# A change to a kernel

A Trainium2 kernel in raw Bass. Each change is traced through the code before it is run; then its result is given, and at the end why.

## The inputs

From the reference program:

~~~python
kernel_name = 'mk_macaron_d2_jaxref_r8_16f5ef'
~~~

The reference program's inputs, by name, type and shape:

~~~text
L0_attn_x: float32 [2, 2048, 128]
L0_attn_ln_w: float32 [128]
L0_attn_ln_b: float32 [128]
L0_attn_in_proj_w: float32 [772, 128]
L0_attn_conv_w: float32 [512, 4]
L0_attn_conv_b: float32 [512]
L0_attn_dt_bias: float32 [4]
L0_attn_A_log: float32 [4]
L0_attn_D: float32 [4]
L0_attn_norm_w: float32 [256]
L0_attn_out_proj_w: float32 [128, 256]
L0_ffn_weight: float32 [128, 128]
L0_ffn_gate_w: float32 [8, 128]
L0_ffn_lora_U: float32 [8, 16, 128]
L0_ffn_lora_V: float32 [8, 128, 16]
L1_attn_Wq: float32 [128, 128]
L1_attn_bq: float32 [128]
L1_attn_Wk: float32 [128, 128]
L1_attn_bk: float32 [128]
L1_attn_Wv: float32 [128, 128]
L1_attn_bv: float32 [128]
L1_attn_Wp: float32 [128, 128]
L1_attn_bp: float32 [128]
L1_ffn_gate_w: float32 [8, 128]
L1_ffn_experts_gate_up: float32 [8, 352, 128]
L1_ffn_experts_down: float32 [8, 128, 176]
L1_ffn_shared_gate_w: float32 [352, 128]
L1_ffn_shared_up_w: float32 [352, 128]
L1_ffn_shared_down_w: float32 [128, 352]
L1_ffn_shared_expert_gate_w: float32 [1, 128]
~~~

## The kernel

This version passes the check below. Parts that the changes do not touch are left out, as marked.

~~~python
from contextlib import ExitStack
from itertools import accumulate
import numpy as np
import concourse.bass as bass
import concourse.mybir as mybir
from concourse.alu_op_type import AluOpType as ALU
ACT = mybir.ActivationFunctionType
F32 = mybir.dt.float32
BF16 = mybir.dt.bfloat16
U32 = mybir.dt.uint32
I32 = mybir.dt.int32
AX = mybir.AxisListType
P = 128
BATCH, SEQ, DM = 2, 2048, 128
TILES_PER_BLOCK = 4
T4 = range(TILES_PER_BLOCK)
BT = TILES_PER_BLOCK * P
NBLK = BATCH * SEQ // BT
BLK_PER_BATCH = SEQ // BT
E0, RANK = 8, 16
UG = E0 * RANK + E0
HEADS, HDIM, DSTATE, DCONV = 4, 64, 128, 4
DINNER = HEADS * HDIM
XBC_CHUNKS = (DINNER + 2 * DSTATE) // P
CH_B, CH_C = DINNER // P, DINNER // P + 1
HALO = DCONV - 1
CHUNKS = 3
PRES, KEPT = 2, 6
FOLDED = [(2, 3), (2, 3)]
TAPPED = [tuple(c for c in range(XBC_CHUNKS) if c not in folded) for folded in FOLDED]
# ... lines 31 to 33 left out
IHALF = IEXP // 2
SCH = 3
SCW = -(-ISHARED // (2 * SCH)) * 2
GATES = E1 + 1
ROUNDS = 2
SIZES = (4, 4, 4, 2, 2)
GROUPS = range(len(SIZES))
START = [0, *accumulate(SIZES)]
GROUP_OF = [g for g in GROUPS for _ in range(SIZES[g])]
NT = [n * TILES_PER_BLOCK for n in SIZES]
MAXT = [(TOPK * n * P + E1 * (P - 1)) // P for n in NT]
PAIRS = [-(-n // 2) for n in MAXT]
PAIR0 = [0, *accumulate(PAIRS)]
PAIR_OF = [(g, t) for g in GROUPS for t in range(PAIRS[g])]
MOST_NT, MOST_T = max(NT), max(MAXT)
SXS = 6
FOURS0 = [0, *accumulate(TOPK * n for n in SIZES)]
SENT = DM + 2
EMPTY_ROWS = 15
SPARE = EMPTY_ROWS * P + 2
EMPTY_LOADS = [-(-n // EMPTY_ROWS) for n in MAXT]
AHEADS, ADIM = 16, 8
QKV = 3 * DM
VW = QKV + 1
ND = DM + AHEADS
FFN0_W = (P, DM, UG, DM)
PROJ_W = (XBC_CHUNKS * P, DINNER + HEADS, XBC_CHUNKS * DCONV, XBC_CHUNKS, 1, 1)
SCAN_W = (HEADS, HEADS, HEADS, DINNER // P, DINNER // P * DM, P, P)
# ... lines 62 to 67 stand in the diff
CHUNK_AT = [29.3, 29.3, 29.3, 29.3, 29.3, 29.3, 29.3, 29.3]
GAP = 4.9
TAP_STEP = -4.07
FOLD_AT = 35.0
FINISH_AT = [12.7, 12.7, 12.7, 12.7, 12.7, 12.7, 12.7, 12.7]
AGAIN = [3.26, 3.26, 3.26, 3.26, -3.7, 3.26, 3.26, 3.26]
GATED_AT = [25.2, 25.2, 25.2, 25.2, 25.2, 25.2, 25.2, 25.2]
SORTED_AT = [7.0, 7.0, 7.0, 7.0, 7.0]
PAIR_AT = [23.9, 23.9, 23.9, 23.9, 23.9]
PACE = 3.27
COMBINED_AT = [19.3, 19.3, 4.3, 4.3, 4.3]
KV_AT = [104.8, 147.8, 197.8, 141.8, 147.8, 135.8, 147.8, 150.8]
SECOND_AT = [176.0, 209.0, 208.0, 281.0, 431.0, 426.0, 545.0, 515.0]
GATED_AGAIN_AT = [37.0, 37.0, 37.0, 37.0, 47.0, 47.0, 47.0, 47.0]
TAPPED_BY = [sum(len(TAPPED[k // BLK_PER_BATCH]) for k in range(b)) for b in range(NBLK + 1)]
FOLDED_BY = [XBC_CHUNKS * b - n for b, n in enumerate(TAPPED_BY)]
CHUNK = [[t + at + GAP * j for j in T4] for t, at in zip(MAMBA, CHUNK_AT)]
FINISH = [t[3] + at for t, at in zip(CHUNK, FINISH_AT)]
FFN0 = sorted([(FIRST[b], 0, b) for b in range(NBLK)] + [(FINISH[b] + AGAIN[b], 1, b) for b in range(NBLK)])
SECOND = [175.7 + t for t in SECOND_AT]
GATED = [t + at for t, at in zip(FINISH + SECOND, GATED_AT + GATED_AGAIN_AT)]
SORTED = [GATED[START[g + 1] - 1] + SORTED_AT[g] for g in GROUPS]
SEND_AT = [150.0, 150.0, 150.0, 150.0, 150.0]
PAIR = [[SORTED[g] + PAIR_AT[g] + PACE * k for k in range(PAIRS[g])] for g in GROUPS]
COMBINED = [PAIR[g][-1] + COMBINED_AT[g] + 10.0 * (i - START[g]) for i, g in enumerate(GROUP_OF)]
KV = [COMBINED[b] + KV_AT[b] for b in range(4)] + [max(COMBINED[b] + KV_AT[b], SECOND[b - 4] + 16.0) for b in range(4, NBLK)]
FFN0_AT = {(again, b): i for i, (_, again, b) in enumerate(FFN0)}
SEMAPHORES = """
# ... lines 96 to 102 stand in the diff
sx0 sx1 sx2 sx3 sx4 sx5 e_tr e_xT e_gu e_silu e_h e_trh e_hT e_down e_y sent0 sent1 sent2 sent3 added c_add store
k_var k_rstd k_shift k_xn k_turn k_xT k_qkv k_bias k_sub k_exp k_k k_q k_ctx k_ctxsum k_cm
o_turn o_qT o_bias o_num o_div o_addq o_turn2 o_oT o_proj o_res
dve pool place
""".split()
WINDOW, COOLS, WARMS = 3.413, 0.57, 0.9
FILLED = 0.8
FILLER = 0.222
LATENCY, PE_LATENCY, TRANSFER, TABLE = 0.12, 0.25, 2.2, 1.3
ROWS, UNDER_WAY = 1.6, 4
LOADED = 200.0
class Signals:
    def __init__(self, sems):
        self.sems, self.times, self.step, self.began, self.now = sems, {n: [] for n in sems}, {}, 0.0, 0.0
        self.late, self.since, self.filled = LATENCY, 0.0, 0
    def up(self, name, by=1, late=None):
        self.step[name] = by
        self.times[name].append(self.now + (late or (self.late if by == 1 else TRANSFER)))
        return self.sems[name], by
    def when(self, name, value):
        if value < 1:
            return 0.0
        times, nth = self.times[name], -(-value // self.step.get(name, 1))
        return times[nth - 1] if nth <= len(times) else None
class Clock:
    def __init__(self):
        self.window, self.busy, self.speed = 0, 0.0, 0.5
    def run(self, begin, work):
# ... lines 131 to 146 left out
    def wait_ge(self, name, value):
        if value > self.seen.get(name, 0):
            self.seen[name] = value
            assert self.signals.when(name, value) is not None or name == "const", (name, value)
            self.engine.wait_ge(self.signals.sems[name], value)
class Bank:
    def __init__(self, tile):
        self.tile, self.freed = tile, ("const", 0)
class Two:
    def __init__(self, tile, banks):
        self.tile, self.banks = tile, banks
    def frees(self, name, value):
        for bank in self.banks:
# ... lines 160 to 163 left out
        self.banks = [Bank(psum[:, n, :]) for n in range(8)]
    def free(self, n, begin=0.0):
        freed = [self.signals.when(*k.freed) for k in self.banks]
# ... lines 167 to 175 left out
    def tile(self, *key):
        return self.held[key].tile
# ... lines 178 to 180 left out
        before = {}
# ... lines 182 to 211 left out
        self.piece, self.before, self.done = piece, before, -1
# ... lines 213 to 221 left out
        self.banks = [(1 if name == "bank" else 2, n) for name, n in needs if name in ("bank", "two")]
# ... lines 223 to 241 left out
def build(nc, d, out):
    with ExitStack() as ctx:
        def sb(name, shape, dt=F32):
            return ctx.enter_context(nc.sbuf_tensor(name, shape, dt))
        def ring(name, shape, n=2, dt=F32):
            return [sb(f"{name}{i}", shape, dt) for i in range(n)]
        def turned(tiles):
            return [t[:, :, :].rearrange("p j c -> p (j c)") for t in tiles]
        S = Signals({name: ctx.enter_context(nc.semaphore(name)) for name in SEMAPHORES})
# ... lines 251 to 260 left out
        ident, w0, ug0, v0 = views(w_ffn0, *FFN0_W)
# ... lines 262 to 265 left out
        dt_bias, a_log, d_skip, norm_w, out_w, tri_incl, tri_strict = views(w_scan, *SCAN_W)
        out_w = rows_of(out_w, DINNER // P)
        w_gates = sb("w_gates", [P, sum(GATES_W)])
        first_key, gate1, below, tile_start, slot_tile, place, spare, sg_w, su_w, sd_w = views(w_gates, *GATES_W)
        below, sd_w, place = rows_of(below, E1), rows_of(sd_w, SCH), rows_of(place, TOPK)
        w_attn = sb("w_attn", [P, sum(ATTN_W)])
        head_mask, qkv_w, qkv_b, p_w, p_b = views(w_attn, *ATTN_W)
        a_exp = sb("a_exp", [P, HEADS])
        gu_w = sb("gu_w", [P, E1 * 2 * IEXP])
        d_w = sb("d_w", [IHALF, E1 * 2 * DM])
        banks = Banks(ctx.enter_context(nc.psum_tensor("psum", [P, 8, 512], F32)), S)
        LNW = 4 * 6 + 4 * 2 + 4 + 4 + 4
        f0_ln = ring("f0_ln", [P, LNW])
        f0_xn = ring("f0_xn", [P, 4, DM])
        f0_xT = turned(f0_xn)
        f0_ex = ring("f0_ex", [P, 2, 2, E0])
        f0_gg = ring("f0_gg", [P, 2, 2, E0])
        f0_mx = ring("f0_mx", [P, 3, 2, 2])
        f0_tg = ring("f0_tg", [P, 4, DM])
        f0_tT = turned(f0_tg)
        m_ln = ring("m_ln", [P, LNW + 4 + 4 + 4 + 4])
        m_xh = ring("m_xh", [P, HALO + BT])
        m_xb = [t[:, HALO:].rearrange("p (j c) -> p j c", j=4) for t in m_xh]
        m_xT = [t[:, HALO:] for t in m_xh]
        m_halo = ring("m_halo", [P, XBC_CHUNKS, HALO])
        m_pre = ring("m_pre", [P, HALO + BT], PRES)
        m_cv = ring("m_cv", [P, XBC_CHUNKS, BT])
        m_g = ring("m_g", [P, 4, DINNER])
# ... lines 294 to 302 stand in the diff
        m_gT = [t[:, :, :].rearrange("p j c -> p (j c)").rearrange("p (c t) -> p c t", t=BT) for t in m_g]
        state = ring("state", [P, DINNER])
        state_q = sb("state_q", [P, DINNER])
        g_ln = ring("g_ln", [P, LNW])
        g_xn = ring("g_xn", [P, 4, SENT], KEPT)
        g_xT = ring("g_xT", [P, BT])
        g_g = ring("g_g", [P, 4, 4 * E1 + 4])
        g_s = ring("g_s", [P, 8, 4])
        s_sg = ring("s_sg", [P, SCH, BT])
        r_chosen = ring("r_chosen", [P, TOPK, MOST_NT * E1])
        r_score = ring("r_score", [P, MOST_NT])
        r_any = ring("r_any", [P, (MOST_NT + 1) * E1], dt=BF16)
        r_slot = ring("r_slot", [P, TOPK, MOST_NT], dt=U32)
        r_expert = ring("r_expert", [P, MOST_T], dt=I32)
        r_before = sb("r_before", [P, 2, (MOST_NT + 1) * E1], BF16)
        r_rank = sb("r_rank", [P, MOST_NT * E1])
        r_e = sb("r_e", [P, 4, E1])
        r_ee = sb("r_ee", [P, max(MOST_NT, E1, MOST_T) * E1])
        r_st = sb("r_st", [P, 3, max(TOPK * MOST_NT, MOST_T)])
        e_sx = ring("e_sx", [P, 2, SENT], SXS)
        e_xT = [t[:, :, 0:DM] for t in e_sx]
        e_h = ring("e_h", [P, 2 * 2 * P])
        e_hT = e_h
        e_y = ring("e_y", [P, 2, DM], 4)
        c_ys = sb("c_ys", [P, 2, TILES_PER_BLOCK, TOPK, DM])
        c_y = [c_ys[:, n, :, :, :] for n in range(2)]
        unused = c_ys[:, :, :, :, :].rearrange("p n j k c -> p (n j k c)")[:, 0:EMPTY_ROWS * SENT]
        k_ln = ring("k_ln", [P, LNW])
        k_xn = ring("k_xn", [P, 4, DM])
        k_xT = turned(k_xn)
        k_qkv = ring("k_qkv", [P, 4, VW])
        k_st = sb("k_st", [P, 3, 4 * 2 * AHEADS])
        a_q = ring("a_q", [P, 4, DM], BLK_PER_BATCH)
        a_ctx = ring("a_ctx", [P, DM + 1])
        a_cm = ring("a_cm", [P, DM + AHEADS])
        fold_w = {c: a_q[n] for n, c in enumerate(SCALED)}
        o_di = ring("o_di", [P, 2, 2, AHEADS])
# ... lines 340 to 344 left out
        carried = lambda k: k - -(-k // (SEQ // P))
# ... lines 346 to 348 left out
        def heads(ap, h=HEADS):
            return ap.rearrange("p (h c) -> p h c", h=h)
        def per_head(ap):
            return ap.unsqueeze(2).broadcast_to([P, HEADS, HDIM])
# ... lines 353 to 373 left out
        def kept(b):
            return list(enumerate(TAPPED[b // BLK_PER_BATCH], TAPPED_BY[b]))
        def left(b, n):
            return 0 if b % BLK_PER_BATCH == 0 else TAPPED_BY[b - 1] + n + 1
        def folded(b):
            return list(enumerate(FOLDED[b // BLK_PER_BATCH], FOLDED_BY[b]))
# ... lines 380 to 384 left out
        def tensor_program(e, on):
# ... lines 386 to 391 left out
            def transposes(bank, src, n=4, rows=P):
                for j in range(n):
                    last = e.transpose(bank.tile[0:rows, j * P:(j + 1) * P], src(j), ident[:, :])
# ... lines 395 to 436 left out
            def mamba(b):
                T, s, first = MAMBA[b], b % 2, b % BLK_PER_BATCH == 0
                xT, cv, dtt = m_xT[s], m_cv[s], m_dt[s]
                dt3 = dtt[:, :, :].rearrange("p k (j h) -> p k j h", h=HEADS)
# ... lines 441 to 447 left out
                for j in T4:
                    yield T + 9.5 + j * 0.6, 0.43, ("bank", 1), ("m_z", 4 * b + j), ("w_proj", 16), ("m_xT", b + 1), ("m_out", b - 1), ("m_gated", 4 * b - 4)
# ... lines 450 to 454 left out
                    e.matmul(bank.tile[:, 0:DINNER + HEADS], xT[:, j * P:(j + 1) * P], zdt_w[:, :],
                             start=True, stop=True).then_inc(*S.up("m_z"))
                    bank.freed = ("m_dtraw", 4 * b + j + 1)
                for n, (k, c) in enumerate(kept(b)):
                    yield T + 12.0 + TAP_STEP * n, 0.86, ("bank", 1), ("m_xbc", k), ("m_Y", 4 * b - 4), ("m_conv", k + 1 - PRES)
                    bank = banks.take(("m_xbc", k))
                    on.wait_ge(*bank.freed)
                    e.matmul(bank.tile[:, :], xbc_w[:, c * P:(c + 1) * P], xT[:, :],
                             start=True, stop=True).then_inc(*S.up("m_xbc"))
                    bank.freed = ("m_tap", k + 1)
                for n, (k, c) in enumerate(folded(b)):
                    yield T + FOLD_AT + 3.6 * n, 3.43, ("bank", 1), ("w_fold", len(SCALED)), ("m_fold", k), ("m_cvf", k - 1)
                    bank = banks.take(("m_fold", k))
                    on.wait_ge(*bank.freed)
                    keep_busy(bank)
                    on.wait_ge("w_fold", len(SCALED))
                    for tap in range(DCONV):
                        last = e.matmul(bank.tile[:, :], fold_w[c][:, tap, :], m_xh[s][:, tap:tap + BT],
                                        start=(tap == 0), stop=(tap == DCONV - 1))
                    last.then_inc(*S.up("m_fold"))
                    bank.freed = ("m_cvf", k + 1)
                yield T + 20.0, 0.66, ("bank", 1), ("m_y", 4 * b - 4), ("w_scan", 16), ("const", 3), ("m_dta", b + 1)
                bank = banks.take(("m_sums", b))
                on.wait_ge(*bank.freed)
                keep_busy(bank)
                on.wait_ge("w_scan", 16)
                on.wait_ge("const", 3)
                on.wait_ge("m_dta", b + 1)
                n = 4 * HEADS
                e.matmul(bank.tile[:, 0:n], tri_incl[:, :], dtt[:, 9, :], start=True, stop=True)
                e.matmul(bank.tile[:, n:2 * n], tri_strict[:, :], dtt[:, 9, :], start=True, stop=True)
                e.matmul(bank.tile[:, 2 * n:3 * n], ones[:, :], dtt[:, 9, :],
                         start=True, stop=True).then_inc(*S.up("m_sums"))
                bank.freed = ("m_exps", b + 1)
                yield None
            def chunk(b, j):
                s, first = b % 2, b % BLK_PER_BATCH == 0
                cv = m_cv[s]
# ... lines 493 to 500 stand in the diff
                on.wait_ge("m_cv", TAPPED_BY[b + 1] - (CH_C in TAPPED[b // BLK_PER_BATCH]))
                on.wait_ge("m_cvf", FOLDED_BY[b + 1] - (CH_C in FOLDED[b // BLK_PER_BATCH]))
                transposes(bank, lambda c: cv[:, c, tok], 3).then_inc(*S.up("m_tr"))
                bank.freed = ("m_xt", k + 1)
                bank = banks.take(("m_G", k))
                on.wait_ge(*bank.freed)
                on.wait_ge("m_cv", TAPPED_BY[b + 1])
                on.wait_ge("m_cvf", FOLDED_BY[b + 1])
                e.matmul(bank.tile[:, 0:P], cv[:, CH_B, tok], cv[:, CH_C, tok],
                         start=True, stop=True).then_inc(*S.up("m_G"))
# ... lines 511 to 519 stand in the diff
                on.wait_ge(*bank.freed)
                keep_busy(bank)
                on.wait_ge("m_xds", k + 1)
                e.matmul(bank.tile[:, 0:DINNER], ch[:, 2 * P:3 * P], ch[:, 6 * P:8 * P],
                         start=True, stop=True).then_inc(*S.up("m_S"))
                bank.freed = ("m_state", k + 1)
                yield (t + 4.5, 1.26, ("bank", 1), ("m_M", k + 1), ("m_xdt", k + 1),
                       ("m_state", 0 if first and j == 0 else k))
                bank = banks.take(("m_Y", k))
                on.wait_ge(*bank.freed)
                keep_busy(bank)
                if not (first and j == 0):
                    on.wait_ge("m_state", k)
                    e.matmul(bank.tile[:, DINNER:2 * DINNER], cv[:, CH_C, tok], state[(k + 1) % 2][:, :],
                             start=True, stop=True)
                on.wait_ge("m_M", k + 1)
                on.wait_ge("m_xdt", k + 1)
                for h in range(HEADS):
                    c = slice(h * HDIM, (h + 1) * HDIM)
                    last = e.matmul(bank.tile[:, c], m_et[k % 2][:, h, :],
                                    ch[:, 4 * P + h * HDIM:4 * P + (h + 1) * HDIM], start=True, stop=True)
                last.then_inc(*S.up("m_Y"))
                bank.freed = ("m_y", k + 1)
                yield None
            def finish(b):
                T, s = FINISH[b], b % 2
                for c in range(DINNER // P):
                    yield T + 0.5 * c, 0.43, ("bank", 1), ("m_gturn", 2 * b + c), ("m_gated", 4 * b + 4)
                    bank = banks.take(("m_gT", 2 * b + c))
                    on.wait_ge(*bank.freed)
                    keep_busy(bank)
                    on.wait_ge("m_gated", 4 * b + 4)
# ... lines 552 to 708 left out
            def attn_out(b):
# ... lines 710 to 717 left out
                bank.freed = ("o_qT", b + 1)
                yield T + 1.5, 0.96, ("two", 1), ("o_proj", b), ("o_qT", b + 1), ("k_cm", b // BLK_PER_BATCH + 1)
# ... lines 720 to 723 left out
                on.wait_ge("o_qT", b + 1)
                on.wait_ge("k_cm", b // BLK_PER_BATCH + 1)
                for j in T4:
                    last = e.matmul(two.banks[j // 2].tile[:, (j % 2) * ND:(j % 2 + 1) * ND], o_qT[:, j * P:(j + 1) * P],
# ... lines 728 to 736 left out
                bank.freed = ("o_oT", b + 1)
                yield T + 9.0, 0.88, ("bank", 1), ("o_oT", b + 1)
# ... lines 739 to 741 left out
                on.wait_ge("o_oT", b + 1)
                for j in T4:
                    last = e.matmul(bank.tile[:, j * P:(j + 1) * P], o_oT[:, j * P:(j + 1) * P], p_w[:, :],
# ... lines 745 to 753 left out
        def vector_program(e, on):
# ... lines 755 to 777 left out
            def ffn0(i):
# ... lines 779 to 794 left out
                wide = lambda ap: ap.unsqueeze(3).broadcast_to([P, 2, 2, E0])
# ... lines 796 to 808 left out
                for k in range(2):
                    last = e.tensor_tensor(f0_tg[s][:, 2 * k:2 * k + 2, :].rearrange("p j (e r) -> p j e r", r=RANK),
                                           ug[:, k, :, 0:E0 * RANK].rearrange("p j (e r) -> p j e r", r=RANK),
                                           gg[:, k, :, :].unsqueeze(3).broadcast_to([P, 2, E0, RANK]), ALU.mult)
# ... lines 813 to 818 left out
            def mamba(b):
                T, s, first, x = MAMBA[b], b % 2, b % BLK_PER_BATCH == 0, blk(b)
                dtt, cv, g, ex = m_dt[s], m_cv[s], m_g[s], m_ex[s]
                dt3 = dtt[:, :, :].rearrange("p k (j h) -> p k j h", h=HEADS)
                row = lambda k: dtt[:, k, :]
# ... lines 824 to 832 left out
                e.scalar_tensor_tensor(shifted, mv[:, :, 0].unsqueeze(1).broadcast_to([P, 2, 4]), -1.0, rstd, ALU.mult, ALU.mult)
                e.tensor_scalar(grown, rstd[:, 0, :], 1.0, None, ALU.add).then_inc(*S.up("m_shift"))
                for j in T4:
                    yield T + 11.0 + 0.6 * j, 0.16, ("m_dtraw", 4 * b + j), ("m_silu_z", 4 * b + j + 1), ("m_gated", 4 * b - 4), ("w_scan", 16)
                    on.wait_ge("w_scan", 16)
                    on.wait_ge("m_gated", 4 * b - 4)
                    on.wait_ge("m_silu_z", 4 * b + j + 1)
                    e.tensor_tensor(dt3[:, 0, j, :], banks.tile("m_z", 4 * b + j)[:, DINNER:DINNER + HEADS], dt_bias[:, :],
# ... lines 841 to 847 left out
                settled()
                own(e.reciprocal(row(4), row(3)))
                settled()
                own(e.scalar_tensor_tensor(row(5), row(2), ATANH[7], row(4), ALU.mult, ALU.mult))
                settled()
                own(e.scalar_tensor_tensor(row(6), row(5), 1.0 / ATANH[7] ** 2, row(5), ALU.mult, ALU.mult))
                settled()
                own(e.scalar_tensor_tensor(row(7), row(6), ATANH[6] / ATANH[7], row(6), ALU.add, ALU.mult))
                settled()
                for k in (5, 4, 3, 2, 1):
                    own(e.scalar_tensor_tensor(row(7), row(7), ATANH[k] / ATANH[7], row(6), ALU.add, ALU.mult))
                    settled()
                own(e.scalar_tensor_tensor(row(7), row(7), ATANH[0] / ATANH[7], row(5), ALU.add, ALU.mult))
                settled()
                own(e.scalar_tensor_tensor(row(8), row(0), 0.0, row(7), ALU.max, ALU.add))
                settled()
                on.wait_ge("a_exp", 1)
                e.scalar_tensor_tensor(dt3[:, 9, :, :], dt3[:, 8, :, :], -1.0, a_exp[:, :].unsqueeze(1).broadcast_to([P, 4, HEADS]),
                                       ALU.mult, ALU.mult).then_inc(*S.up("m_dta"))
                for n, (k, c) in enumerate(kept(b)):
                    yield T + 15.0 + TAP_STEP * n, 2.5, ("m_conv", k), ("m_tap", k + 1), ("m_halo_in", k + 1)
                    pre = m_pre[k % PRES]
                    on.wait_ge("m_tap", k + 1)
                    on.wait_ge("m_halo_in", k + 1)
                    for tap in range(HALO):
                        v = e.scalar_tensor_tensor(cv[:, c, :], pre[:, tap:tap + BT], conv_w[:, c, tap:tap + 1], cv[:, c, :],
                                                   ALU.mult, ALU.add)
                        if tap < HALO - 1:
# ... lines 876 to 881 stand in the diff
                yield None
            def chunk(b, j):
                first, ex = b % BLK_PER_BATCH == 0, m_ex[b % 2]
                t, k = CHUNK[b][j], 4 * b + j
                hj = slice(j * HEADS, (j + 1) * HEADS)
                ch, et = m_ch[k % CHUNKS], m_et[k % 2]
                xt, gm, x_d = ch[:, 0:3 * P], ch[:, 3 * P:4 * P], ch[:, 8 * P:10 * P]
                old, new = state[(k + 1) % 2], state[k % 2]
                yield t + 1.0, 0.28, ("m_G", k + 1)
                on.wait_ge("m_G", k + 1)
                e.tensor_tensor(gm, banks.tile("m_G", k)[:, 0:P], tri_incl[:, :], ALU.mult).then_inc(*S.up("m_gm"))
# ... lines 893 to 900 stand in the diff
                if first and j == 0:
                    on.wait_ge("m_stateq", carried(k))
                    e.tensor_copy(new[:, :], banks.tile("m_S", k)[:, 0:DINNER]).then_inc(*S.up("m_state"))
                else:
                    on.wait_ge("m_stateq", carried(k + 1))
                    e.tensor_tensor(new[:, :], state_q[:, :], banks.tile("m_S", k)[:, 0:DINNER],
                                    ALU.add).then_inc(*S.up("m_state"))
                yield t + 6.0, 1.27, ("m_Y", k + 1), ("m_dx", k + 1)
                ybank = banks.tile("m_Y", k)
                on.wait_ge("m_Y", k + 1)
                on.wait_ge("m_dx", k + 1)
                v = e.tensor_tensor(x_d, ybank[:, 0:DINNER], x_d, ALU.add)
                if not (first and j == 0):
                    own(v)
                    own(e.tensor_tensor(heads(xt[:, 0:DINNER]), heads(ybank[:, DINNER:2 * DINNER]),
                                        per_head(ex[:, 0, hj]), ALU.mult))
                    settled()
                    v = e.tensor_tensor(x_d, x_d, xt[:, 0:DINNER], ALU.add)
                v.then_inc(*S.up("m_y"))
                yield None
            def finish(b):
                T, s, x = FINISH[b], b % 2, blk(b)
                yield T + 5.0, 1.15, ("m_out", b + 1), ("m_rrms", b + 1), ("m_sum", b + 1)
                on.wait_ge("m_out", b + 1)
                on.wait_ge("m_rrms", b + 1)
                on.wait_ge("m_sum", b + 1)
                for j in T4:
                    last = e.scalar_tensor_tensor(x[:, j, :], banks.tile("m_out", b)[:, j * P:(j + 1) * P],
# ... lines 929 to 931 left out
            def gates(i):
# ... lines 933 to 952 left out
                wide = lambda ap: ap.unsqueeze(2).broadcast_to([P, 4, E1])
                keys = first_key[:, :].unsqueeze(1).broadcast_to([P, 4, E1])
# ... lines 955 to 969 left out
                own(e.scalar_tensor_tensor(rest, chosen[0], -3.0e38, below, ALU.mult, ALU.add))
# ... lines 971 to 1008 left out
            def sort(g):
# ... lines 1010 to 1012 left out
                last_of = lambda ap, n: ap.unsqueeze(2).broadcast_to([P, ap.shape[1], n])
                among = lambda ap, n: ap.unsqueeze(1).broadcast_to([P, n, ap.shape[1]])
# ... lines 1015 to 1097 left out
            def attn_kv(b):
# ... lines 1099 to 1119 left out
                wide = lambda ap: ap.unsqueeze(3).broadcast_to([P, 4, ap.shape[2], ADIM])
# ... lines 1121 to 1125 left out
                yield (T + 14.0, 3.6, ("k_exp", b + 1), ("o_addq", b - BLK_PER_BATCH + 1),
                       ("o_turn", b - BLK_PER_BATCH + 1), ("m_fold", FOLDED_BY[NBLK]))
# ... lines 1128 to 1136 left out
                on.wait_ge("m_fold", FOLDED_BY[NBLK])
# ... lines 1138 to 1147 left out
                if nth == BLK_PER_BATCH - 1:
                    on.wait_ge("k_ctxsum", b + 1)
                    own(e.tensor_tensor(cm[:, 0:DM].rearrange("p (h c) -> p h c", c=ADIM),
                                        ctx_t[:, 0:DM].rearrange("p (h c) -> p h c", c=ADIM),
                                        head_mask[:, :].unsqueeze(2).broadcast_to([P, AHEADS, ADIM]), ALU.mult))
# ... lines 1153 to 1155 left out
            def attn_out(b):
# ... lines 1157 to 1164 left out
                on.wait_ge("m_Y", 4 * NBLK)
                for k in range(2):
                    last = e.tensor_tensor(o[:, 2 * k:2 * k + 2, :].rearrange("p j (h c) -> p j h c", c=ADIM),
                                           nd[:, k, :, 0:DM].rearrange("p j (h c) -> p j h c", c=ADIM),
                                           di[:, k, :, :].unsqueeze(3).broadcast_to([P, 2, AHEADS, ADIM]), ALU.mult)
# ... lines 1170 to 1183 left out
        def scalar_program(e, on):
            def normalise(dst, src, t, done):
                _, _, _, rstd, shifted = ln_parts(t)
                for j in T4:
                    last = e.activation(dst[:, j, :], src[:, j, :], ACT.Identity, scale=rstd[:, j:j + 1],
                                        bias=shifted[:, j:j + 1])
# ... lines 1190 to 1192 left out
            def ffn0(i):
# ... lines 1194 to 1202 left out
                yield T + 7.2, 0.23, "exp", ("f0_sub", i + 1)
                on.wait_ge("f0_sub", i + 1)
                ex = f0_ex[s][:, :, :, :]
                e.activation(ex, ex, ACT.Exp).then_inc(*S.up("f0_exp"))
# ... lines 1207 to 1210 left out
            def mamba(b):
                T, s, x = MAMBA[b], b % 2, blk(b)
                dtt, cv, g, ex = m_dt[s], m_cv[s], m_g[s], m_ex[s]
                _, _, rstd, shifted, _ = m_ln_parts(m_ln[s])
                yield T + 3.0, 1.65, ("m_shift", b + 1), ("m_xbc", TAPPED_BY[max(b - 1, 0)]), ("m_fold", FOLDED_BY[max(b - 1, 0)])
                on.wait_ge("m_shift", b + 1)
                on.wait_ge("m_xbc", TAPPED_BY[max(b - 1, 0)])
                on.wait_ge("m_fold", FOLDED_BY[max(b - 1, 0)])
                for j in T4:
                    last = e.activation(m_xb[s][:, j, :], x[:, j, :], ACT.Identity, scale=rstd[:, 1, j:j + 1],
                                        bias=shifted[:, 1, j:j + 1])
                last.then_inc(*S.up("m_xn"))
                yield (T + 8.7, 1.0, ("w_proj", 16), ("m_turn", b + 1), ("m_out", b - 1), ("const", 3), ("m_fold", FOLDED_BY[b]))
                on.wait_ge("w_proj", 16)
                on.wait_ge("m_turn", b + 1)
                on.wait_ge("m_fold", FOLDED_BY[b])
                if FOLDED[b // BLK_PER_BATCH] and b % BLK_PER_BATCH == 0:
                    on.wait_ge("const", 3)
                    e.activation(m_xh[s][:, 0:HALO], ones[:, 0:HALO], ACT.Copy, scale=0.0)
                if FOLDED[b // BLK_PER_BATCH] and b % BLK_PER_BATCH < BLK_PER_BATCH - 1:
                    e.activation(m_xh[1 - s][:, 0:HALO], banks.tile("m_x", b)[:, BT - HALO:], ACT.Identity, scale=ln_w[:, 0:1],
                                 bias=ln_b[:, 0:1])
                e.activation(m_xT[s][:, :], banks.tile("m_x", b)[:, :], ACT.Identity, scale=ln_w[:, 0:1],
                             bias=ln_b[:, 0:1]).then_inc(*S.up("m_xT"))
                for j in T4:
                    yield T + 10.2 + 0.6 * j, 0.38, "silu", ("m_silu_z", 4 * b + j), ("m_z", 4 * b + j + 1), ("m_out", b - 1)
                    on.wait_ge("m_out", b - 1)
                    on.wait_ge("m_z", 4 * b + j + 1)
                    e.activation(g[:, j, :], banks.tile("m_z", 4 * b + j)[:, 0:DINNER], ACT.Silu).then_inc(*S.up("m_silu_z"))
                for n, (k, c) in enumerate(kept(b)):
                    pre = m_pre[k % PRES]
                    yield (T + 12.5 + TAP_STEP * n, 1.3, ("m_tap", k), ("m_xbc", k + 1), ("m_conv", k + 1 - PRES), ("m_halo_out", k + 1 - PRES),
                           ("m_Y", 4 * b - 4))
                    bank = banks.tile("m_xbc", k)
                    on.wait_ge("m_xbc", k + 1)
                    on.wait_ge("m_conv", k + 1 - PRES)
                    on.wait_ge("m_halo_out", k + 1 - PRES)
                    e.activation(pre[:, HALO:HALO + BT], bank[:, :], ACT.Copy)
# ... lines 1249 to 1256 stand in the diff
                             ACT.Exp).then_inc(*S.up("m_exps"))
                yield None
            def residual(b):
                x = blk(b)
                _, _, _, shifted, grown = m_ln_parts(m_ln[b % 2])
                yield MAMBA[b] + 25.0, 1.65, ("m_xn", b + 1)
                on.wait_ge("m_xn", b + 1)
                for j in T4:
                    last = e.activation(x[:, j, :], x[:, j, :], ACT.Identity, scale=grown[:, j:j + 1],
                                        bias=shifted[:, 0, j:j + 1])
                last.then_inc(*S.up("m_sum"))
                yield None
            def softplus(b):
                dtt = m_dt[b % 2]
                yield MAMBA[b] + 13.6, 0.21, "exp", ("m_neg", b + 1)
                on.wait_ge("m_neg", b + 1)
                e.activation(dtt[:, 2, :], dtt[:, 1, :], ACT.Exp).then_inc(*S.up("m_spexp"))
                yield None
            def folds(b, k, c):
                cv = m_cv[b % 2]
                yield MAMBA[b] + 17.0, 0.7, "silu", ("m_fold", k + 1), ("m_Y", 4 * b - 4)
                on.wait_ge("m_fold", k + 1)
                on.wait_ge("m_Y", 4 * b - 4)
                e.activation(cv[:, c, :], banks.tile("m_fold", k)[:, :], ACT.Silu, bias=conv_b[:, c:c + 1]).then_inc(*S.up("m_cvf"))
                yield None
            def conv(b, n, k, c):
                cv = m_cv[b % 2]
                yield MAMBA[b] + (17.5 + TAP_STEP * n if n < 3 else 23.0), 0.63, "silu", ("m_conv", k + 1)
                on.wait_ge("m_conv", k + 1)
                e.activation(cv[:, c, :], cv[:, c, :], ACT.Silu).then_inc(*S.up("m_cv"))
                yield None
# ... lines 1288 to 1300 stand in the diff
                on.wait_ge("m_res", b - 1)
                on.wait_ge("m_sq", k)
                e.activation(m_sq[:, :], g[:, j, :], ACT.Square, accum_out=m_rs[s][:, 0, j:j + 1]).then_inc(*S.up("m_sq"))
                yield None
            def finish(b):
                T, s = FINISH[b], b % 2
                for c in range(DINNER // P):
                    k = 2 * b + c
                    yield T + 0.8 + 0.5 * c, 0.69, ("m_gT", k), ("m_gturn", 2 * b + 2), ("m_sq", 4 * b + 4)
                    on.wait_ge("m_gturn", 2 * b + 2)
                    on.wait_ge("m_sq", 4 * b + 4)
                    e.activation(m_gT[s][:, c, :], banks.tile("m_gT", k)[:, :], ACT.Copy,
                                 scale=norm_w[:, c:c + 1]).then_inc(*S.up("m_gT"))
                yield None
            def gates(i):
                T, s, b = GATED[i], i % 2, i % NBLK
                yield T + 3.0, 1.65, ("g_shift", i + 1), *given_out(i)
                for signal in given_out(i):
                    on.wait_ge(*signal)
                on.wait_ge("g_shift", i + 1)
                normalise(g_xn[i % KEPT][:, :, 0:DM], blk(b), g_ln[s], "g_xn")
                yield T + 4.7, 0.6, ("g_turn", i + 1), ("s_up", SCH * (i - 1))
                on.wait_ge("g_turn", i + 1)
                on.wait_ge("s_up", SCH * (i - 1))
                copy(g_xT[s][:, :], banks.tile("g_x", i)[:, :], "g_xT")
                yield T + 7.2, 0.29, "exp", ("g_sub", i + 1), ("s_res", i - 1)
                logits = banks.tile("g_logits", i)[:, 0:4 * GATES].rearrange("p (j e) -> p j e", e=GATES)
                on.wait_ge("g_sub", i + 1)
                on.wait_ge("s_res", i - 1)
                e.activation(g_s[s][:, 6, :], logits[:, :, E1], ACT.Exp, scale=-1.0).then_inc(*S.up("g_sgexp"))
                e.activation(g_g[s][:, 0, :], g_g[s][:, 0, :], ACT.Exp).then_inc(*S.up("g_exp"))
# ... lines 1332 to 1338 left out
            def experts(g, t):
# ... lines 1340 to 1355 left out
                for j in range(m):
                    last = e.activation(e_y[k % 4][:, j, :], banks.tile("e_y", k)[:, j * P:(j + 1) * P], ACT.Copy,
                                        scale=e_sx[k % SXS][:, j, DM + 1:DM + 2])
                last.then_inc(*S.up("e_y"))
                yield None
            def attn_kv(b):
# ... lines 1362 to 1369 left out
                yield T + 13.0, 1.06, "exp", ("k_sub", b + 1)
                qk = k_qkv[s][:, :, 0:2 * DM]
                on.wait_ge("k_sub", b + 1)
                e.activation(qk, qk, ACT.Exp).then_inc(*S.up("k_exp"))
                yield None
            def attn_out(b):
# ... lines 1376 to 1379 left out
                on.wait_ge("m_Y", 4 * NBLK)
                copy(o_qT[:, :], banks.tile("o_q", b)[:, :], "o_qT")
                yield T + 8.2, 0.6, ("o_turn2", b + 1)
                on.wait_ge("o_turn2", b + 1)
                copy(o_oT[:, :], banks.tile("o_o", b)[:, :], "o_oT")
                yield None
            def decays():
                yield MAMBA[0] + 3.5, 0.1, "exp", ("w_scan", 16)
                on.wait_ge("w_scan", 16)
                e.activation(a_exp[:, :], a_log[:, :], ACT.Exp).then_inc(*S.up("a_exp"))
# ... lines 1390 to 1400 left out
        def gpsimd_program(e, on):
# ... lines 1402 to 1410 left out
            def mamba(b):
                T, s, first, x = MAMBA[b], b % 2, b % BLK_PER_BATCH == 0, blk(b)
                dtt, ex, g, rs = m_dt[s], m_ex[s], m_g[s], m_rs[s]
                _, veps, rstd, _, _ = m_ln_parts(m_ln[s])
                yield T + 2.0, 1.64, ("m_var", b + 1)
                on.wait_ge("m_var", b + 1)
                on.wait_ge("const", 1)
                e.tensor_tensor(rstd, veps, neghalf[:, :].unsqueeze(1).broadcast_to([P, 2, 4]), ALU.pow).then_inc(*S.up("m_rstd"))
                for n, (k, c) in enumerate(kept(b)):
                    pre = m_pre[k % PRES]
                    yield T + 11.5 + TAP_STEP * n, 0.19, ("m_halo_in", k), ("m_conv", k + 1 - PRES), ("m_halo_out", k + 1 - PRES), ("m_halo_out", left(b, n))
                    on.wait_ge("m_conv", k + 1 - PRES)
                    on.wait_ge("m_halo_out", k + 1 - PRES)
                    on.wait_ge("m_halo_out", left(b, n))
                    if first:
                        e.memset(pre[:, 0:HALO], 0.0).then_inc(*S.up("m_halo_in"))
                    else:
                        e.tensor_copy(pre[:, 0:HALO], m_halo[(b + 1) % 2][:, c, :]).then_inc(*S.up("m_halo_in"))
                yield None
            def halo(b, n, k, c):
                yield MAMBA[b] + 14.5 + TAP_STEP * n, 0.19, ("m_tap", k + 1), ("m_halo_in", k + 1)
                on.wait_ge("m_tap", k + 1)
                on.wait_ge("m_halo_in", k + 1)
                e.tensor_copy(m_halo[b % 2][:, c, :], m_pre[k % PRES][:, BT:BT + HALO]).then_inc(*S.up("m_halo_out"))
                yield None
            def chunk(b, j):
                first = b % BLK_PER_BATCH == 0
                dtt, ex, g = m_dt[b % 2], m_ex[b % 2], m_g[b % 2]
                t, k = CHUNK[b][j], 4 * b + j
                hj = slice(j * HEADS, (j + 1) * HEADS)
# ... lines 1441 to 1451 stand in the diff
                e.tensor_tensor(heads(x_dt), xh, per_head(dtt[:, 8, hj]), ALU.mult).then_inc(*S.up("m_xdt"))
                on.wait_ge("m_dtr", b + 1)
                e.tensor_tensor(heads(x_dtr), xh, per_head(dtt[:, 10, hj]), ALU.mult).then_inc(*S.up("m_xds"))
                e.tensor_tensor(heads(x_d), xh, per_head(d_skip[:, :]), ALU.mult).then_inc(*S.up("m_dx"))
                if not (first and j == 0):
                    yield t + 4.2, 0.57, ("m_state", k), ("m_exps", b + 1)
                    on.wait_ge("m_state", k)
                    on.wait_ge("m_exps", b + 1)
                    e.tensor_tensor(heads(state_q[:, :]), heads(state[(k + 1) % 2][:, :]), per_head(ex[:, 2, hj]),
                                    ALU.mult).then_inc(*S.up("m_stateq"))
                yield t + 9.0, 0.69, ("m_y", k + 1), ("m_silu_z", k + 1)
                on.wait_ge("m_y", k + 1)
                on.wait_ge("m_silu_z", k + 1)
                e.tensor_tensor(g[:, j, :], ch[:, 8 * P:10 * P], g[:, j, :], ALU.mult).then_inc(*S.up("m_gated"))
                yield None
            def finish(b):
                T, rs = FINISH[b], m_rs[b % 2]
                yield T + 0.5, 1.29, ("m_sq", 4 * b + 4), ("m_res", b - 1)
                on.wait_ge("m_sq", 4 * b + 4)
                on.wait_ge("m_res", b - 1)
                e.tensor_scalar(rs[:, 1, :], rs[:, 0, :], 1.0 / DINNER, EPS, ALU.mult, ALU.add).then_inc(*S.up("pool"))
                on.wait_ge("pool", b + 1)
                e.tensor_tensor(rs[:, 2, :], rs[:, 1, :], neghalf[:, :], ALU.pow).then_inc(*S.up("m_rrms"))
                yield None
            def gates(i):
                yield GATED[i] + 2.0, 1.02, ("g_var", i + 1)
                on.wait_ge("g_var", i + 1)
# ... lines 1479 to 1524 left out
            def attn_out(b):
# ... lines 1526 to 1529 left out
                e.tensor_tensor(x, x, p_b[:, :].unsqueeze(1).broadcast_to([P, 4, DM]), ALU.add).then_inc(*S.up("o_bias"))
# ... lines 1531 to 1549 left out
            def tri_cast():
                yield MAMBA[0] + 1.0, 0.55, ("w_scan", 16)
                on.wait_ge("w_scan", 16)
                e.tensor_copy(tri_b[:, :], tri_incl[:, :]).then_inc(*S.up("const"))
                yield None
            def taps():
                for c in SCALED:
                    yield MAMBA[0] + 2.0, 1.15, ("w_proj", 16), ("w_taps", 16 * len(SCALED))
                    on.wait_ge("w_proj", 16)
                    on.wait_ge("w_taps", 16 * len(SCALED))
                    e.tensor_tensor(fold_w[c][:, :, :], fold_w[c][:, :, :],
                                    xbc_w[:, c * P:(c + 1) * P].unsqueeze(1).broadcast_to([P, DCONV, P]),
                                    ALU.mult).then_inc(*S.up("w_fold"))
# ... lines 1563 to 1569 left out
        def sync_program(e, on):
# ... lines 1571 to 1583 left out
            for n, c in enumerate(SCALED):
                issued(256)
                e.dma_start(fold_w[c][:, :, :], d["taps"][:, n, :, :]).then_inc(*S.up("w_taps", 16))
# ... lines 1587 to 1644 left out
def every_row(a):
    return np.broadcast_to(np.asarray(a, np.float32).reshape(1, -1), (P, np.size(a)))
# ... lines 1647 to 1699 left out
~~~

## The check

Each version is built for the chip and then run in the instruction-level simulator with its race detector on. The run must end, and the outputs must be finite and agree with the reference within bounds. A version can fail by a data race, a semaphore race, a deadlock, NaN or inf, wrong values, a read of memory that it has not written, or a refusal by the build. The simulator fills memory that was never written with NaN and refuses most reads of bytes that still belong to an earlier tile. The race detector takes semaphore waits and drains, with what follows from them, as order. Queue order serves between TensorE's matmuls and transposes, except in the row-tile case below; on another engine it does not order a compute instruction's write after an earlier compute instruction's read, whatever the distance. It also counts as data races, when nothing orders them, two engines on one PSUM bank and 32-partition quadrant, reads included; two matmuls from different row tiles of one tiling mode into one bank and quadrant; and two Pool instructions in which different Q7 cores both read or both write the same 16 partitions, the cores being counted from each operand's start partition. A wait on an engine's compute instruction covers its earlier compute instructions. Most reads of SBUF or PSUM bytes last written under another tensor's name are refused, padding included.

## Change 1, to the kernel above

~~~diff
--- before.py
+++ after.py
@@ -62,6 +62,7 @@
 GATES_W = (E1, GATES, E1 * E1, MOST_NT, MOST_T, TOPK * MOST_NT, EMPTY_ROWS, SCH * SCW, SCH * SCW, SCH * DM)
 ATTN_W = (AHEADS, QKV, QKV, DM, DM)
 EPS = 1e-5
+LARGEST = 3.0e38
 ATANH = [2.0 / (2 * k + 1) for k in range(8)]
 FIRST = [-6.0, 20.1, 58.2, 69.3, 100.4, 125.5, 150.6, 175.7]
 MAMBA = [16.3, 41.4, 66.5, 91.6, 116.7, 141.8, 166.9, 192.0]
@@ -96,7 +97,7 @@
 in0 in1 in2 in3 x4 w_ffn0 w_proj w_scan w_gates w_late const a_exp
 f0_var f0_rstd f0_shift f0_xn f0_turn f0_xT f0_ug f0_sub f0_exp f0_tg f0_tgT f0_tT f0_out f0_res
 m_var m_rstd m_shift m_xn m_sum m_turn m_xT m_z m_silu_z m_dtraw m_neg m_spexp m_dta m_sums m_exps m_dtr
-w_taps w_fold m_fold m_cvf m_xbc m_tap m_halo_in m_halo_out m_conv m_cv m_seg m_tr m_G m_xt m_gm m_D m_decay m_xdt m_xds m_dx m_M m_S m_Y
+w_taps w_fold m_fold m_cvf m_xbc m_tap m_halo_in m_halo_out m_conv m_cv m_run m_tr m_G m_xt m_gm m_D m_decay m_xdt m_xds m_dx m_M m_S m_Y
 m_state m_stateq m_y m_gated m_sq m_rrms m_gturn m_gT m_out m_res
 g_var g_rstd g_shift g_xn g_turn g_xT g_logits g_sub g_sgexp g_exp g_any g_weight g_score s_gate s_up s_silu s_h s_down s_res
 r_before r_rank r_free r_slot r_expert empty zeros scatter0 scatter1
@@ -294,9 +295,9 @@
         m_dt = ring("m_dt", [P, 11, 4 * HEADS])
         m_ex = ring("m_ex", [P, 3, 4 * HEADS])
         m_rs = ring("m_rs", [P, 3, 4])
-        m_seg = ring("m_seg", [P, HEADS, P])
-        m_et = m_seg
-        o_qT, o_oT = (t[:, :, :].rearrange("p h t -> p (h t)") for t in m_seg)
+        m_et = ring("m_et", [P, HEADS, P])
+        m_run = ring("m_run", [P, 4 * HEADS])
+        o_qT, o_oT = (t[:, :, :].rearrange("p h t -> p (h t)") for t in m_et)
         o_o = o_oT.rearrange("p (j c) -> p j c", c=DM)
         m_ch = ring("m_ch", [P, 10 * P], CHUNKS)
         m_sq = sb("m_sq", [P, DINNER])
@@ -493,8 +494,8 @@
                 t, k = CHUNK[b][j], 4 * b + j
                 tok = slice(j * P, (j + 1) * P)
                 ch = m_ch[k % CHUNKS]
-                yield (t, 1.4, ("bank", 3), ("m_gated", k + 1 - CHUNKS), ("m_cv", TAPPED_BY[b + 1]), ("m_cvf", FOLDED_BY[b + 1]),
-                       ("m_seg", k + 1))
+                yield (t, 0.98, ("bank", 3), ("m_gated", k + 1 - CHUNKS), ("m_cv", TAPPED_BY[b + 1]), ("m_cvf", FOLDED_BY[b + 1]),
+                       ("m_run", b + 1))
                 bank = banks.take(("m_tr", k))
                 on.wait_ge(*bank.freed)
                 keep_busy(bank)
@@ -511,9 +512,10 @@
                 bank.freed = ("m_gm", k + 1)
                 bank = banks.take(("m_D", k))
                 on.wait_ge(*bank.freed)
-                on.wait_ge("m_seg", k + 1)
-                e.matmul(bank.tile[:, :], tri_strict[:, :], m_seg[k % 2][:, :, :].rearrange("p h t -> p (h t)"),
-                         start=True, stop=True).then_inc(*S.up("m_D"))
+                on.wait_ge("m_run", b + 1)
+                for h in range(HEADS):
+                    last = e.transpose(bank.tile[:, h * P:(h + 1) * P], m_run[s][:, j * HEADS + h:j * HEADS + h + 1].broadcast_to([P, P]), ident[:, :])
+                last.then_inc(*S.up("m_D"))
                 bank.freed = ("m_decay", k + 1)
                 yield t + 4.0, 0.43, ("bank", 1), ("m_xds", k + 1)
                 bank = banks.take(("m_S", k))
@@ -876,6 +878,10 @@
                             own(v)
                             settled()
                     v.then_inc(*S.up("m_conv"))
+                yield T + 22.9, 0.2, ("m_sums", b + 1), ("m_Y", 4 * b - 4)
+                on.wait_ge("m_sums", b + 1)
+                on.wait_ge("m_Y", 4 * b - 4)
+                e.tensor_scalar(m_run[s][:, :], banks.tile("m_sums", b)[:, 0:4 * HEADS], -1.0, None, ALU.mult).then_inc(*S.up("m_run"))
                 yield T + 23.6, 0.23, ("m_exps", b + 1)
                 on.wait_ge("m_exps", b + 1)
                 e.tensor_tensor(row(10), row(8), ex[:, 1, :], ALU.mult).then_inc(*S.up("m_dtr"))
@@ -893,8 +899,8 @@
                 yield t + 2.5, 0.82, ("m_decay", k + 1), ("m_gm", k + 1)
                 on.wait_ge("m_decay", k + 1)
                 on.wait_ge("m_gm", k + 1)
-                e.tensor_tensor(et[:, :, :], et[:, :, :], gm.unsqueeze(1).broadcast_to([P, HEADS, P]),
-                                ALU.mult).then_inc(*S.up("m_M"))
+                e.scalar_tensor_tensor(et[:, :, :], et[:, :, :], LARGEST, gm.unsqueeze(1).broadcast_to([P, HEADS, P]),
+                                       ALU.min, ALU.mult).then_inc(*S.up("m_M"))
                 yield t + 5.0, 0.42, ("m_S", k + 1), ("m_Y", k), ("m_stateq", carried(k + 1))
                 on.wait_ge("m_S", k + 1)
                 on.wait_ge("m_Y", k)
@@ -1249,8 +1255,8 @@
                     on.wait_ge("m_Y", 4 * b - 4)
                     e.activation(cv[:, c, :], bank[:, :], ACT.Identity, scale=conv_w[:, c, HALO:HALO + 1],
                                  bias=conv_b[:, c:c + 1]).then_inc(*S.up("m_tap"))
-                yield T + 23.2, 0.21, "exp", ("m_sums", b + 1), ("m_y", 4 * b - 4), ("m_stateq", carried(4 * b - 4))
-                on.wait_ge("m_sums", b + 1)
+                yield T + 23.2, 0.21, "exp", ("m_run", b + 1), ("m_y", 4 * b - 4), ("m_stateq", carried(4 * b - 4))
+                on.wait_ge("m_run", b + 1)
                 on.wait_ge("m_y", 4 * b - 4)
                 on.wait_ge("m_stateq", carried(4 * b - 4))
                 e.activation(ex[:, :, :], banks.tile("m_sums", b)[:, 0:12 * HEADS].rearrange("p (k n) -> p k n", k=3),
@@ -1288,13 +1294,16 @@
             def chunk(b, j):
                 s, g = b % 2, m_g[b % 2]
                 t, k = CHUNK[b][j], 4 * b + j
-                yield t + 1.0, 1.1, "exp", ("m_tr", k + 1), ("m_gated", k + 1 - CHUNKS), ("m_D", k + 1)
+                yield t + 1.0, 1.55, "exp", ("m_tr", k + 1), ("m_gated", k + 1 - CHUNKS), ("m_D", k + 1), ("m_Y", k - 1)
                 on.wait_ge("m_tr", k + 1)
                 on.wait_ge("m_gated", k + 1 - CHUNKS)
                 copy(m_ch[k % CHUNKS][:, 0:3 * P], banks.tile("m_tr", k)[:, 0:3 * P], "m_xt")
                 on.wait_ge("m_D", k + 1)
-                e.activation(m_et[k % 2][:, :, :], banks.tile("m_D", k)[:, :].rearrange("p (h t) -> p h t", h=HEADS),
-                             ACT.Exp).then_inc(*S.up("m_decay"))
+                on.wait_ge("m_Y", k - 1)
+                for h in range(HEADS):
+                    last = e.activation(m_et[k % 2][:, h, :], banks.tile("m_D", k)[:, h * P:(h + 1) * P], ACT.Exp, scale=-1.0,
+                                        bias=m_run[s][:, j * HEADS + h:j * HEADS + h + 1])
+                last.then_inc(*S.up("m_decay"))
                 yield t + 10.0, 0.4, ("m_gated", k + 1), ("m_rrms", b - 1), ("m_res", b - 1), ("m_sq", k)
                 on.wait_ge("m_gated", k + 1)
                 on.wait_ge("m_rrms", b - 1)
@@ -1441,11 +1450,6 @@
                 ch = m_ch[k % CHUNKS]
                 xh = heads(ch[:, 0:DINNER])
                 x_dt, x_dtr, x_d = (ch[:, (4 + 2 * n) * P:(6 + 2 * n) * P] for n in range(3))
-                yield t - 1.2, 1.0, ("m_dta", b + 1), ("m_Y", k - 1)
-                on.wait_ge("m_dta", b + 1)
-                on.wait_ge("m_Y", k - 1)
-                e.tensor_tensor(m_seg[k % 2][:, :, :], tri_incl[:, :].unsqueeze(1).broadcast_to([P, HEADS, P]),
-                                dtt[:, 9, hj].unsqueeze(2).broadcast_to([P, HEADS, P]), ALU.mult).then_inc(*S.up("m_seg"))
                 yield t + 1.5, 1.73, ("m_xt", k + 1), ("m_gated", k + 1 - CHUNKS), ("m_dtr", b + 1)
                 on.wait_ge("m_xt", k + 1)
                 on.wait_ge("m_gated", k + 1 - CHUNKS)
~~~

### Trace

1. Hunks in order.
   - `LARGEST = 3.0e38` is added.
   - Semaphore `m_seg` becomes `m_run`, so the count is unchanged.
   - `m_seg` ring goes; `m_et` is its own ring [P,4,128] x2, `m_run` [P,16] x2 is new, and `o_qT`/`o_oT` alias `m_et`.
   - PE chunk: the yield needs `m_run` b+1, and D becomes four transposes of a broadcast `m_run` column.
   - DVE mamba: new `tensor_scalar` from the `m_sums` bank into `m_run[s]`.
   - DVE chunk: M becomes min with LARGEST, then mult.
   - ACT mamba: exps waits on `m_run` instead of `m_sums`.
   - ACT chunk: one Exp becomes four with scale -1 and bias `m_run`, plus a wait on `m_Y` k-1.
   - Pool chunk: the `m_seg` product is removed with its waits `m_dta` b+1 and `m_Y` k-1.

2. Algebra. The old D[s,t] = sum over k of strict[k,s]·incl[k,t]·dta[k], the sum over s<k<=t. `m_sums` columns 0:16 hold `tri_incl` transposed times dta, the inclusive running sum c at each partition. `m_run` = -c. The transpose of column j*4+h repeated 128 times gives out[i,t] = -c[t] on every partition i. The activation forms -1·(-c[t]) + (-c[s]) = c[t]-c[s], the same sum for t>=s. Column order (j h) matches `dt3` and `hj`. For j=0,h=0 column 0; j=2,h=1 column 9; j=3,h=3 column 15, the last of 16. The diagonal is exactly 0 if the fp32 transpose carries values through.

3. Upper part t<s: can it spoil the result? There dta is negative, so c[t]-c[s] is positive and Exp may overflow to +inf; the Trainium skill (ScalarE: Activation LUTs) says exp gives +Inf for +Inf and overflows far positive. Then `ALU.min` with 3.0e38 makes it finite, and gm is 0 there because gm was multiplied by `tri_incl`. 3e38·0 = 0. For t>=s the exponent is <=0, so min changes nothing. M is finite. An inf may stand in `m_et` between ACT and DVE, depending on dt magnitudes; a check that objects to intermediates is the remaining doubt.

4. Precision. c may reach some hundreds, where an fp32 step is about 3e-5; the difference therefore errs by about 1e-4 at worst in the exponent. That is small against usual bounds.

5. Legality. The transpose input is an SBUF [P,P] view with free step 0, fp32, output in 128-column slices of one bank: 4·128·4 = 2048 bytes, exactly one bank. Each transpose may clear the bank's written bits but nothing accumulates there, and the PSUM page states that four transposes packed in a bank are fine. `tensor_scalar` reads one PSUM operand and writes SBUF. The STT has two SBUF tensors with both starting at partition 0 and an immediate. Bias [P,1] from SBUF is legal.

6. `m_run` before first read. b=0: DVE waits `m_sums` 1, writes `m_run[0]`, increments to 1. PE waits `m_run` 1 before D of k=0. ACT reads it as bias after `m_D` 1, which follows PE's wait, and also waited on `m_run` 1 for exps. All 16 columns are written at once.

7. `m_run` overwrite. Block b=2 writes `m_run[0]` after `m_Y` 4, meaning Y of k=3 done. PE's transposes of k=0..3 precede that; ACT's bias reads precede `m_decay` 4, which DVE waited for before `m_M` 4, which PE waited for before Y. At b=7 the wait is `m_Y` 24, k=23, last of block 5. Both readers are covered, as is the DVE write of b-2.

8. `m_sums` bank. Two engines now read it. DVE reads after `m_sums` b+1, ACT only after `m_run` b+1, so reads do not overlap. The next owner waits `m_exps` b+1, which follows both. Is ACT still ordered behind PE? Through DVE's wait on `m_sums`, yes.

9. `m_et` reuse. ACT writes `m_et[k%2]` at k; the last reader is PE's Y of k-2. `on.wait_ge("m_Y", k - 1)` covers exactly it. k=0: value -1, skipped; k=1: 0, skipped; k=2: 1, Y of 0; k=31: 30, Y of 29. DVE's in-place M of k-2 lies before that Y. The removed Pool wait used to carry this, and its replacement sits before the four activations.

10. Other work carried by removed `m_dta` wait on Pool: x_dt reads `dtt[:, 8, hj]`. Is row 8's DVE write still ordered? Pool waits `m_xt` k+1; ACT waited `m_tr` k+1; PE issues tr only once `m_run` b+1 exists, hence after it issued `m_sums` b, before which it waited `m_dta` b+1. DVE's row 8 write precedes `m_dta`. Thus the chain closes, relying on the yield requirement fixing PE's issue order; the later D in the same piece asserts `m_run` already emitted. Row 10 keeps its own `m_dtr` wait.

11. Removed `m_Y` k-1 on Pool: x_dt writes ch[k%3], last read by Y of k-3. `m_gated` k-2 covers gated k-3, after `m_y` k-2, after Y of k-3. For k=3 that is `m_gated` 1. state_q is guarded by `m_state` k. gm on DVE at k overwrites what M of k-3 read; `m_G` k+1 follows PE's earlier wait on `m_M` k-2, before Y of k-3, already issued since tr needs `m_gated` k-2. Closed.

12. dtt rows of b-2: row 9 is read by PE in `m_sums` only; DVE's rewriting waits `m_gated` 4b-4, later than Y and so later than those matmuls.

13. D bank: `m_decay` k+1 fires on the last of four activations; a wait covers earlier ones. The bank returns only then. `m_D` fires on the last transpose, and matmuls complete in order.

14. `o_qT`, `o_oT` on `m_et`: ACT and DVE wait `m_Y` 32, after every PE read and DVE/ACT write of `m_et`. The tensor name is the same as the bytes' last writer.

15. Cycles. PE sums -> DVE `m_run` -> ACT exps -> DVE `m_dtr`; PE chunk needs `m_run`. DVE's wait on `m_Y` 4b-4 is listed in its yield, and `wait_ge` asserts each target except `const` was already emitted, so no new wait points forward. ACT's new `m_Y` k-1 is listed too; Y of k-2 does not need decay of k. Three banks per chunk are unchanged. SBUF growth is 128 bytes per partition before padding.

16. Weighing. The riskiest new access is ACT's write of `m_et` over Y's operand, closed by `on.wait_ge("m_Y", k - 1)`; next is Pool's read of row 8, closed by the chain through `m_tr`. The residual risks are an intermediate inf and shifted issue order in unprinted code. The forecast is a pass.

Verdict before the run: it passes the check (chance of passing: 80 in 100).

### Result

The version produced NaN or inf.

~~~text
NonfiniteError: dt.float32@psum_set+384:[[4096, 128], [1, 128]]_acted has 127 nonfinite elements, 0.775146484375%
~~~

## Trying a fix

Step 3 found it. `psum_set+384` with `[1, 128]` is head 3's slice of a D bank; 127 of 16384 `Exp` outputs overflowed before `ALU.min`. The four-`Exp` loop is at fault: exponents need a bound before `Exp`, and DVE can subtract and clamp them in fp32.

~~~diff
--- before.py
+++ after.py
@@ -98,5 +98,5 @@
 f0_var f0_rstd f0_shift f0_xn f0_turn f0_xT f0_ug f0_sub f0_exp f0_tg f0_tgT f0_tT f0_out f0_res
 m_var m_rstd m_shift m_xn m_sum m_turn m_xT m_z m_silu_z m_dtraw m_neg m_spexp m_dta m_sums m_exps m_dtr
-w_taps w_fold m_fold m_cvf m_xbc m_tap m_halo_in m_halo_out m_conv m_cv m_run m_tr m_G m_xt m_gm m_D m_decay m_xdt m_xds m_dx m_M m_S m_Y
+w_taps w_fold m_fold m_cvf m_xbc m_tap m_halo_in m_halo_out m_conv m_cv m_run m_tr m_G m_xt m_gm m_D m_gap m_decay m_xdt m_xds m_dx m_M m_S m_Y
 m_state m_stateq m_y m_gated m_sq m_rrms m_gturn m_gT m_out m_res
 g_var g_rstd g_shift g_xn g_turn g_xT g_logits g_sub g_sgexp g_exp g_any g_weight g_score s_gate s_up s_silu s_h s_down s_res
@@ -517,5 +517,5 @@
                     last = e.transpose(bank.tile[:, h * P:(h + 1) * P], m_run[s][:, j * HEADS + h:j * HEADS + h + 1].broadcast_to([P, P]), ident[:, :])
                 last.then_inc(*S.up("m_D"))
-                bank.freed = ("m_decay", k + 1)
+                bank.freed = ("m_gap", k + 1)
                 yield t + 4.0, 0.43, ("bank", 1), ("m_xds", k + 1)
                 bank = banks.take(("m_S", k))
@@ -897,4 +897,11 @@
                 on.wait_ge("m_G", k + 1)
                 e.tensor_tensor(gm, banks.tile("m_G", k)[:, 0:P], tri_incl[:, :], ALU.mult).then_inc(*S.up("m_gm"))
+                yield t + 1.3, 1.0, ("m_D", k + 1), ("m_Y", k - 1)
+                on.wait_ge("m_D", k + 1)
+                on.wait_ge("m_Y", k - 1)
+                for h in range(HEADS):
+                    last = e.tensor_scalar(et[:, h, :], banks.tile("m_D", k)[:, h * P:(h + 1) * P],
+                                           m_run[b % 2][:, j * HEADS + h:j * HEADS + h + 1], 0.0, ALU.subtract, ALU.max)
+                last.then_inc(*S.up("m_gap"))
                 yield t + 2.5, 0.82, ("m_decay", k + 1), ("m_gm", k + 1)
                 on.wait_ge("m_decay", k + 1)
@@ -1295,14 +1302,10 @@
                 s, g = b % 2, m_g[b % 2]
                 t, k = CHUNK[b][j], 4 * b + j
-                yield t + 1.0, 1.55, "exp", ("m_tr", k + 1), ("m_gated", k + 1 - CHUNKS), ("m_D", k + 1), ("m_Y", k - 1)
+                yield t + 1.0, 1.1, "exp", ("m_tr", k + 1), ("m_gated", k + 1 - CHUNKS), ("m_gap", k + 1)
                 on.wait_ge("m_tr", k + 1)
                 on.wait_ge("m_gated", k + 1 - CHUNKS)
                 copy(m_ch[k % CHUNKS][:, 0:3 * P], banks.tile("m_tr", k)[:, 0:3 * P], "m_xt")
-                on.wait_ge("m_D", k + 1)
-                on.wait_ge("m_Y", k - 1)
-                for h in range(HEADS):
-                    last = e.activation(m_et[k % 2][:, h, :], banks.tile("m_D", k)[:, h * P:(h + 1) * P], ACT.Exp, scale=-1.0,
-                                        bias=m_run[s][:, j * HEADS + h:j * HEADS + h + 1])
-                last.then_inc(*S.up("m_decay"))
+                on.wait_ge("m_gap", k + 1)
+                e.activation(m_et[k % 2][:, :, :], m_et[k % 2][:, :, :], ACT.Exp, scale=-1.0).then_inc(*S.up("m_decay"))
                 yield t + 10.0, 0.4, ("m_gated", k + 1), ("m_rrms", b - 1), ("m_res", b - 1), ("m_sq", k)
                 on.wait_ge("m_gated", k + 1)
~~~

DVE stores max(c[s] - c[t], 0), so `Exp` with scale -1 stays within 0 and 1, unchanged for t>=s. `m_gap` orders DVE before ACT and frees the D bank; `m_Y` k-1 guards the tile, and `m_D` orders DVE after its own `m_run` write. One more semaphore and an added DVE piece are the new risks: the left-out scheduler may object, or a pointer beside an immediate may be refused. Neither seems likely. Chance of passing: 84 in 100.

The patched version passed the check.

The run confirms that with the exponent clamped at 0 before `Exp` no NaN or inf remains, and that the added semaphore and DVE piece are accepted; the patched version was not run on a chip. The patch cures the fault. It gives up the subtraction fused into ACT's `Exp`, which now waits for four more DVE instructions. `ALU.min` with `LARGEST` is left over: `et` no longer exceeds 1.

## Why change 1 failed

The deciding rule is the stated check, under which a version fails by NaN or inf. The message shows that it is applied to an activation's own result, not only to the outputs.

Before the change, the product of `tri_strict` and the masked `m_seg` summed over s<k<=t. For t<s that sum is empty, so `Exp` saw 0 there.

On a chip, the code's arithmetic gives min(inf, 3.0e38)·0 = 0; that is not run.

The trace in hindsight. Step 3 reached the place and dismissed it: "An inf may stand in `m_et` between ACT and DVE", left as "the remaining doubt". It went on as if a value clamped before use would be accepted, although the check lists "NaN or inf" as a failure of its own and does not limit it to the outputs.

Step 4 already supplied the size: "c may reach some hundreds". With a difference of more than about 88.7 inside one 128-token chunk, step 3's "may overflow" becomes expected. The two steps were never joined. The constant `LARGEST = 3.0e38` in the diff is itself a sign that infinities were expected, since a finite `et` times a zero in `gm` needs no clamp.

Step 16 then ranked the write to `m_et` as the riskiest access and left the inf as a residue. The deciding counts in the ordering steps 7 and 9 hold: `m_Y` 4 is the Y of k=3, `m_Y` 24 that of k=23, and `m_Y` k-1 that of k-2.

To carry over. When a masked decay product is replaced by exp of a difference of running sums, bound the exponent on the masked side too. A clamp or zero mask after the Exp does not help where the check rejects inf in the Exp's own result.
